# A change to a kernel

A Trainium2 kernel in raw Bass. Each change is traced through the code before it is run; then its result is given, and at the end why.

## The inputs

The reference program's inputs, by name, type and shape:

~~~text
x: float32 [64, 64, 128]
ctx_1024: float32 [64, 64, 128]
g_xattn: float32 [2]
g_ffn: float32 [2]
L0_xattn_Wq: float32 [128, 128]
L0_xattn_Wk: float32 [128, 128]
L0_xattn_Wv: float32 [128, 128]
L0_xattn_Wo: float32 [128, 128]
L0_ffn_ln1_w: float32 [2, 128]
L0_ffn_ln1_b: float32 [2, 128]
L0_ffn_ln2_w: float32 [2, 128]
L0_ffn_ln2_b: float32 [2, 128]
L0_ffn_wq: float32 [2, 128, 128]
L0_ffn_wk: float32 [2, 128, 128]
L0_ffn_wv: float32 [2, 128, 128]
L0_ffn_wo: float32 [2, 128, 128]
L0_ffn_bq: float32 [2, 128]
L0_ffn_bk: float32 [2, 128]
L0_ffn_bv: float32 [2, 128]
L0_ffn_bo: float32 [2, 128]
L0_ffn_gate_w: float32 [2, 128, 8]
L0_ffn_gate_b: float32 [2, 8]
L0_ffn_e_w1: float32 [2, 8, 128, 512]
L0_ffn_e_b1: float32 [2, 8, 512]
L0_ffn_e_w2: float32 [2, 8, 512, 128]
L0_ffn_e_b2: float32 [2, 8, 128]
L1_xattn_Wi_w: float32 [8, 384]
L1_xattn_Wi_b: float32 [8]
L1_xattn_Wf_w: float32 [8, 384]
L1_xattn_Wf_b: float32 [8]
L1_xattn_gn_w: float32 [128]
L1_xattn_gn_b: float32 [128]
L1_ffn_weight_int8: int8 [128, 128]
L1_ffn_weight_scale: float32 [128, 1]
L1_ffn_bias: float32 [128]
~~~

## The kernel

This version passes the check below. Parts that the changes do not touch are left out, as marked.

~~~python
from contextlib import ExitStack
import concourse.bass as bass
from concourse import mybir
P = 128
NSEQ, SEQ, D = 64, 64, 128
TOK = NSEQ * SEQ
NT = TOK // P
SPT = P // SEQ
HEADS, HD = 16, 8
MH, MHD = 8, 16
NE, DFF = 8, 512
CH = DFF // P
BLK = 512
NB = TOK // BLK
# ... lines 15 to 21 stand in the diff
CHT = NT // NCH
QW = QT * P
TURN = P
# ... lines 25 to 46 left out
def seen(eng, sem, value):
    if isinstance(value, int) and value <= 0:
        return
    eng.wait_ge(sem, value)
# ... lines 51 to 73 left out
def chained(eng, segments, hooks=(), n=NT, unroll=4):
# ... lines 75 to 78 left out
    def at(i):
# ... lines 80 to 108 left out
def build(nc, A, out):
    with ExitStack() as ctx:
        def sb(name, shape, dt=F32):
            return ctx.enter_context(nc.sbuf_tensor(name, shape, dt))
# ... lines 113 to 116 left out
        def tile(buf, t):
            return buf[:, bass.ds(t * P, P)]
# ... lines 119 to 121 left out
        inner, h_t = inner_all[:, 0:TOK], h_all[:, 0:TOK]
# ... lines 123 to 131 left out
        wg_t = sb("wg_t", [P, 2, 2 * MH])
# ... lines 133 to 136 left out
        rowb = sb("rowb", [P, 5 * D + 20])
        tg = sb("tg", [P, 4])
        coef = sb("coef", [P, 4])
# ... lines 140 to 149 stand in the diff
        block_ones = sb("block_ones", [P, P])
        block_tri = sb("block_tri", [P, P])
        delta = sb("delta", [P, MH, SEQ])
# ... lines 153 to 157 left out
        before = sb("before", [NSEQ, NSEQ])
# ... lines 159 to 173 left out
        xcts = sb("xcts", [P, 2, 2, P])
        xts, cts = xcts[:, :, 0, :], xcts[:, :, 1, :]
        ctx_in = sb("ctx_in", [P, 2, D])
# ... lines 177 to 184 stand in the diff
        rowmax = sb("rowmax", [P, 2, HEADS])
        work = sb("work", [P, 2 * CH * BLK])
        wraw = work[:, 2048:2560].rearrange("p (k d) -> p k d", k=4)
        hx = work[:, 0:2 * BLK].rearrange("p (b n) -> p b n", b=2)
        onehot_b = work[:, :].rearrange("p (b j n) -> p b j n", b=4, n=P)
        tw1s = work[:, 0:2 * DFF].rearrange("p (b n) -> p b n", b=2)
# ... lines 191 to 197 stand in the diff
        shifted = work[:, 0:2048].rearrange("p (b n) -> p b n", b=2)
        probs = work[:, 2048:4096].rearrange("p (b n) -> p b n", b=2)
        w1s = work[:, 0:2 * DFF].rearrange("p (b n) -> p b n", b=2)
# ... lines 201 to 205 left out
        recip = sb("recip", [P, 2, HEADS])
# ... lines 207 to 270 left out
        ps_s = psum("ps_s", 1024)
        ps_t = psum("ps_t", 1024)
# ... lines 273 to 275 left out
        ps_v = psum("ps_v", 512)
        x_d = nc.dram_tensor("x_rows", (TOK, D), F32, kind="Internal").ap()
        y_d = nc.dram_tensor("y_rows", (YROWS, D), F32, kind="Internal").ap()
# ... lines 279 to 285 stand in the diff
        rows_ps rows_added
        xg_tr cg_tr xg_sb cg_sb gates_ps gates_sb gate_link gexp_ready gln_ready
        csum_ps avec_ready adiag_ready a_ready d_ready ctil_ready qcopy_ready col_ready sum_ready cent_ready sqsum_ready gained negmd_ready emd_ready
# ... lines 289 to 291 left out
        S = {n: sem(n) for n in names.split()}
# ... lines 293 to 301 left out
        CH_CROSS, CH_EARLY, CH_LATE, CH_PRE0, CH_SELF1, CH_PRE1, CH_MLSTM, CH_NORM1 = range(8)
        AT_MEANS, AT_ROOT, AT_RSTD = NT - 2, NT - 1, NT
        AT_MEANS2, AT_ROOT2, AT_RSTD2 = NT + 7, NT + 8, NT + 9
        ATT = {"x": 0, 0: NT, 1: 2 * NT, "m": 3 * NT}
        TB = {"x": 0, 0: NT, 1: 2 * NT}
        UPD = {"x": 0, 0: NT, 1: 4 * NT, "m": 5 * NT}
# ... lines 308 to 336 left out
        for name, at in row_loads:
# ... lines 338 to 345 left out
        for name, at in (("g_xattn", R_G), ("g_ffn", R_G + 2)):
# ... lines 347 to 364 left out
        def _(sp):
# ... lines 366 to 369 left out
            def late_loads():
                for dst, src in small_loads:
                    sp.dma_start(dst, src).then_inc(S["late_loaded"], 16)
                sp.dma_start(b2b[:, :, :], A["L0_ffn_e_b2"][0:1, :, :].to_broadcast([P, NE, D])
                             ).then_inc(S["b2b_loaded"], 16)
            def ctx_load(base):
                def fn(t, par):
                    if isinstance(t, int) and t == 2:
                        late_loads()
                    seen(sp, S["ctx_used"], base + t - 1)
                    sp.dma_start(ctx_in[:, par, :], ctx_v[bass.ds(t, 1), :, :].rearrange("a p d -> p (a d)")
                                 ).then_inc(ctx_loaded[par], 16)
# ... lines 382 to 402 left out
            sp.wait_ge(S["x_updated"], UPD[0] + NT + 2 * NT)
# ... lines 404 to 421 left out
        def _(pool):
            n = [0]
            def fresh(ins):
                n[0] += 1
                ins.then_inc(S["pool_const"], 1)
                pool.wait_ge(S["pool_const"], n[0])
            def select(ap, pattern, base, mult, cmp=ALU.is_ge, fill=0.0):
                fresh(pool.affine_select(out=ap, in_=ap, compare_op=cmp, fill=fill, base=base,
                                         pattern=pattern, channel_multiplier=mult))
            fresh(pool.memset(ident[:, :], 0.0))
            select(ident[:, :], [[-1, P]], 0, 1, ALU.not_equal, 1.0)
            fresh(pool.memset(ones_row[:, :], 1.0))
            CONSTS.append(n[0])
            def head_mask(buf, hh, hd, width, rows_):
                for part_no in range(P // rows_):
                    part = buf[part_no * rows_:(part_no + 1) * rows_, :, :]
                    fresh(pool.memset(part, 1.0))
                    select(part, [[-hd, hh], [0, width]], 0, 1)
                    select(part, [[hd, hh], [0, width]], hd - 1, -1)
            fresh(pool.memset(vst[:, :, :, :, :, :], 0.0))
            for half in range(2):
# ... lines 443 to 452 stand in the diff
                    select(part, [[0, 8], [-1, SEQ]], 0, 1, ALU.is_ge, NEG)
                fresh(pool.memset(ones_b[:, :], 1.0))
                fresh(pool.memset(lower[:, :], 1.0))
                select(lower[:, :], [[1, P]], -1, -1)
                fresh(pool.iota(col_no[:, :], pattern=[[1, P]], base=0, channel_multiplier=0,
                                allow_small_or_imprecise_dtypes=True))
                fresh(pool.iota(turn_col[:, :], pattern=[[1, NTURN]], base=0, channel_multiplier=0,
                                allow_small_or_imprecise_dtypes=True))
                fresh(pool.iota(row_no[:, :], pattern=[[P, NT]], base=0, channel_multiplier=1,
                                allow_small_or_imprecise_dtypes=True))
                fresh(pool.iota(turn_no[:, :, :], pattern=[[1, NTURN], [0, NE]], base=0, channel_multiplier=0,
                                allow_small_or_imprecise_dtypes=True))
                fresh(pool.memset(sum_a[:, :, :], 0.0))
# ... lines 466 to 471 left out
            def other_constants():
# ... lines 473 to 494 left out
                select(before[:, :], [[1, NSEQ]], -1, -1)
                fresh(pool.memset(ones_seq[:, :], 1.0))
                fresh(pool.iota(place_no[:, :], pattern=[[1, PLACES]], base=0, channel_multiplier=0,
                                allow_small_or_imprecise_dtypes=True))
                fresh(pool.iota(pair_no[:, :, :], pattern=[[1, NQUAD], [0, NE]], base=0, channel_multiplier=0,
                                allow_small_or_imprecise_dtypes=True))
                fresh(pool.iota(dump_col[:, :], pattern=[[0, NQUAD], [SEQ, QUAD]], base=TOK, channel_multiplier=0,
                                allow_small_or_imprecise_dtypes=True))
                fresh(pool.iota(col_off[:, :], pattern=[[0, NQUAD], [-SEQ, QUAD]], base=-TOK, channel_multiplier=SEQ,
                                allow_small_or_imprecise_dtypes=True))
                fresh(pool.memset(inner_all[:, TOK:TOK + QN], 0.0))
                fresh(pool.memset(h_all[:, TOK:TOK + QN], 0.0))
                CONSTS.append(n[0])
# ... lines 508 to 518 stand in the diff
                    if l == 0:
                        pool.wait_ge(S["inner_ready"], t + 1)
                    else:
                        pool.wait_ge(S["xn_ready"], SELF1 + t + 1)
                    pool.tensor_tensor(tile(inner, t), tile(inner, t), obias[:, l, :], ALU.add
                                       ).then_inc(S["bias_added"], 1)
                return fn
# ... lines 526 to 560 left out
            pool.wait_ge(S["pre_sb"], 2 * NB)
            pipeline(pool, [(0, quad_rows), (1, second_weights)], NQUAD, 2)
            def query_copy(t, par):
                seen(pool, S["scores_ready"], ATT["m"] + t - 1)
                pool.tensor_copy(qts[:, par, :], h_t[:, bass.ds(t * P, P)]).then_inc(S["qcopy_ready"], 1)
# ... lines 566 to 580 left out
            pool.wait_ge(S["xg_sb"], NB)
# ... lines 582 to 597 left out
        def _(act):
            for dst, src in first_loads:
                act.dma_start(dst, src).then_inc(S["weights_loaded"], 16)
            k = [0]
            def copied(dst, src):
                k[0] += 1
                act.wait_ge(S["setup_t"], k[0])
                nc.scalar.copy(dst, src).then_inc(S["setup_copied"], 1)
# ... lines 606 to 609 left out
            def take_over(t):
# ... lines 611 to 615 left out
                for dst, src in moves.get(t, ()):
                    nc.scalar.copy(dst, src).then_inc(S["setup_copied"], 1)
            def evac_t(base, l, vk, both):
                def fn(t, par):
                    act.wait_ge(S["xt_ready"], TB[base] + t + 1)
                    if vk is None:
                        if isinstance(t, int):
                            take_over(t)
                        i = nc.scalar.copy(xcts[:, par, :, :].rearrange("p a k -> p (a k)"), ps_x[:, 0:2 * P])
                    else:
                        i = nc.scalar.activation(xts[:, par, :], ps_x[:, 0:P], ACT.Identity,
                                                 bias=vec(vk + 1, l), scale=vec(vk, l))
                    i.then_inc(S["xts_ready"], 1)
                return fn
            def evac_qkv(base, l):
                def fn(t, par, slot):
                    act.wait_ge(S["proj_ready"], ATT[base] + t + 1)
                    seen(act, S["scores_ready"], ATT[base] + t - 1)
                    dst = kts[:, par, :, :].rearrange("p s k -> p (s k)")
                    if l is None:
                        nc.scalar.copy(dst, ps_a[:, P:2 * P]).then_inc(S["k_ready"], 1)
                    else:
                        nc.scalar.activation(dst, ps_a[:, P:2 * P], ACT.Identity, bias=vec(5, l)
                                             ).then_inc(S["k_ready"], 1)
                    if l is None:
                        nc.scalar.copy(qts[:, par, :], ps_a[:, 0:P]).then_inc(S["qk_ready"], 1)
                    else:
                        nc.scalar.activation(qts[:, par, :], ps_a[:, 0:P], ACT.Identity, bias=vec(4, l)
                                             ).then_inc(S["qk_ready"], 1)
                    for g in range(2):
                        h_ = slice(64 * g, 64 * g + 64)
                        i = nc.scalar.copy(vst[h_, slot, :, :, g, 0:HD],
                                           ps_a[h_, 2 * P:3 * P].rearrange("p (s j d) -> p s j d", s=SPT, d=HD))
                    i.then_inc(S["vbd_ready"], 1)
                return fn
            def exp_step(base):
                def fn(t, par):
                    act.wait_ge(S["shifted_ready"], ATT[base] + t + 1)
                    nc.scalar.activation(probs[:, par, :], shifted[:, par, :], ACT.Exp, scale=HD ** -0.5
                                         ).then_inc(S["probs_ready"], 1)
                return fn
            def evac_pt(base):
                def fn(t, par):
                    act.wait_ge(S["pt_ready"], ATT[base] + t + 1)
                    nc.scalar.copy(probs_t[:, par, :], ps_t[:, :]).then_inc(S["pts_ready"], 1)
                return fn
            def evac_yt(base):
                def fn(t, par):
                    act.wait_ge(S["yt_ready"], ATT[base] + t + 1)
                    nc.scalar.copy(yts[:, par, :], ps_v[:, P:2 * P]).then_inc(S["yts_ready"], 1)
                return fn
            def inner_step(t, par):
                nc.scalar.activation(tile(inner, t), tile(x_res, t), ACT.Identity, bias=nbias[:, bass.ds(t, 1)],
                                     scale=rstd[:, bass.ds(t, 1)]).then_inc(S["inner_ready"], 1)
# ... lines 670 to 673 left out
            def pre_affine(g):
                act.wait_ge(S["pre_tr"], g + 1)
                seen(act, S["logits_ps"], g - 1)
                nc.scalar.activation(hx[:, g % 2, :], (ps_x, ps_a)[g % 2][:, :], ACT.Identity, bias=vec(3, 0),
                                     scale=vec(2, 0)).then_inc(S["pre_sb"], 1)
            def seq_affine(g):
                act.wait_ge(S["pre_tr"], NB + g + 1)
                nc.scalar.activation(h_t[:, g * BLK:(g + 1) * BLK], (ps_x, ps_a)[g % 2][:, :], ACT.Identity,
                                     bias=vec(3, 1), scale=vec(2, 1)).then_inc(S["pre_sb"], 1)
            def turn_affine(t, par):
                act.wait_ge(S["turn_tr"], t + 1)
                nc.scalar.activation(txs[:, par, :], (ps_x, ps_a)[par][:, 0:TURN], ACT.Identity, bias=vec(3, 0),
                                     scale=vec(2, 0)).then_inc(S["turn_x"], 1)
# ... lines 687 to 692 left out
            def row_std(k, a=0, b=NT, twice=False):
                act.wait_ge(S["vare_ready"], k + 1)
                n_ = 2 if twice else 1
                nc.scalar.activation(stds[:, 0:n_, a:b], vares[:, 0:n_, a:b], ACT.Sqrt).then_inc(S["std_ready"], 1)
# ... lines 697 to 714 left out
            def first_weights(t, par):
                seen(act, S["quad_hid"], t - 1)
                e = act.value_load(expert_of[0:1, bass.ds(t, 1)], min_val=0, max_val=NE - 1)
                nc.scalar.copy(w1s[:, par, :].unsqueeze(1), w1[:, bass.ds(e, 1), :])
# ... lines 719 to 721 left out
            def quad_gelu(t, par):
                act.wait_ge(S["quad_hid"], t + 1)
                seen(act, S["quad_out"], t - 1)
                for c in range(CH):
                    i = nc.scalar.activation(gels[:, par, c * QN:(c + 1) * QN], (ps_s, ps_t)[par][:, c * QN:(c + 1) * QN],
                                             ACT.Gelu, bias=b1s[:, par, c:c + 1])
                i.then_inc(S["quad_gelu"], 1)
# ... lines 729 to 738 stand in the diff
            nc.scalar.activation(gtmp[:, :, :], gtmp[:, :, :], ACT.Exp).then_inc(S["gexp_ready"], 1)
            act.wait_ge(S["gexp_ready"], 1)
            nc.scalar.activation(gtmp[:, :, :], gtmp[:, :, :], ACT.Ln, bias=1.0).then_inc(S["gln_ready"], 1)
            def keys(t, par):
                seen(act, S["scores_ready"], ATT["m"] + t - 1)
                for h in range(4):
                    i = nc.scalar.activation(km16[:, par, :, h, :], inner[:, bass.ds(t * P, P)].rearrange("p (s k) -> p s k", s=SPT),
                                             ACT.Copy, scale=kmask4[:, h, 0:1])
                i.then_inc(S["kbd_ready"], 1)
            def decay_exp(t, par):
                act.wait_ge(S["shifted_ready"], ATT["m"] + t + 1)
                seen(act, S["ctil_ready"], t - 1)
                nc.scalar.activation(probs[:, par, 0:512], shifted[:, par, 0:512], ACT.Exp).then_inc(S["d_ready"], 1)
            def evac_ctil(t, par):
                act.wait_ge(S["pt_ready"], ATT["m"] + t + 1)
                nc.scalar.copy(probs_t[:, par, 0:512], (ps_a, ps_x)[par][:, :]).then_inc(S["pts_ready"], 1)
            def copy_col(t, par):
                act.wait_ge(S["o_ready"], ATT["m"] + t + 1)
# ... lines 757 to 763 left out
            act.wait_ge(S["cg_sb"], NB)
            pipeline(act, [(8, copy_col), (9, square), (6, evac_ctil), (3, decay_exp), (2, keys)])
            act.wait_ge(S["negmd_ready"], 1)
            nc.scalar.activation(csum[:, :, :], csum[:, :, :], ACT.Exp, scale=-1.0).then_inc(S["emd_ready"], 1)
            act.wait_ge(S["gve_ready"], 1)
            nc.scalar.activation(gtmp[:, :, :], lsig[:, :, :], ACT.Sqrt, scale=1.0 / MHD).then_inc(S["gstd_ready"], 1)
            row_std(CH_NORM1)
            act.wait_ge(S["nbias_ready"], 3)
            for t in range(NT):
                nc.scalar.activation(tile(inner, t), tile(x_res, t), ACT.Identity, bias=nbias[:, t:t + 1],
                                     scale=rstd[:, t:t + 1]).then_inc(S["xn_ready"], 1)
# ... lines 775 to 787 left out
        def _(pe):
            pe.wait_ge(S["pool_const"], CONSTS[0])
            pe.wait_ge(S["weights_loaded"], 16 * len(first_loads))
            def mm(o, a, b, start=True, stop=True):
                return nc.tensor.matmul(o, a, b, start=start, stop=stop, skip_group_check=True)
# ... lines 793 to 795 left out
            mm(ps_v[:, 0:20], ones_row[:, :], rows[:, 512:532]).then_inc(S["setup_t"], 1)
            pe.wait_ge(S["setup_copied"], 2)
            def setup_piece(t):
                seat = ps_x[:, 2 * P:4 * P]
                if t == 3:
                    pe.wait_ge(S["dve_setup"], 2)
                    nc.tensor.transpose(seat[:, 0:78], vecs[:, :], ident[0:78, 0:78])
                    mm(seat[:, 80:96], wg_raw[:, 0, :], ident[0:16, 0:16])
                    mm(seat[:, 96:112], wg_raw[:, 1, :], ident[0:16, 0:16], True, False)
                    mm(seat[:, 96:112], wg_raw[:, 2, :], ident[0:16, 0:16], False, True)
                    nc.tensor.transpose(seat[:, P:2 * P], w8f[:, :], ident[:, :])
                elif t in (4, 5):
                    mm(seat, ones_row[:, :], rows[:, (t - 4) * 256:(t - 3) * 256])
                elif t == 6:
                    for l in range(LAYERS):
                        mm(seat[:, l * D:(l + 1) * D], vec(6, l).to_broadcast([P, P]), wself[:, l, 3, :], True, False)
                        mm(seat[:, l * D:(l + 1) * D], ones_row[:, :], rows[:, R_BO + l * D:R_BO + (l + 1) * D],
# ... lines 813 to 818 stand in the diff
            def transposes(base, nbase):
                def fn(t, par):
# ... lines 821 to 826 stand in the diff
                w = (lambda k: wx[:, k, :]) if l is None else (lambda k: wself[:, l, k, :])
                def fn(t, par):
                    pe.wait_ge(S["xts_ready"], TB[base] + t + 1)
                    src = xts[:, par, :] if l is not None else cts[:, par, :]
                    mm(ps_a[:, P:2 * P], w(1), src)
                    mm(ps_a[:, 0:P], w(0), xts[:, par, :])
                    wv = w(2).rearrange("p (j g d) -> p g j d", g=2, d=HD)
                    for s in range(SPT):
                        for g in range(2):
                            at = 2 * P + s * SEQ
                            i = mm(ps_a[64 * g:64 * g + 64, at:at + SEQ].rearrange("p (j d) -> p j d", d=HD),
# ... lines 838 to 858 stand in the diff
                def fn(t, par):
                    pe.wait_ge(S["probs_ready"], ATT[base] + t + 1)
                    for j in range(HEADS // 2):
                        i = nc.tensor.transpose(ps_t[:, j * P:(j + 1) * P], probs[:, par, j * P:(j + 1) * P], ident[:, :])
                    i.then_inc(S["pt_ready"], 1)
                return fn
            def weigh(base):
                def fn(t, par, slot):
                    pe.wait_ge(S["pts_ready"], ATT[base] + t + 1)
                    for j in range(HEADS // 2):
                        for s in range(SPT):
                            i = mm(ps_o[64 * s:64 * s + 64, j * 2 * (HD + 1):(j + 1) * 2 * (HD + 1)],
                                   probs_t[:, par, j * P + s * SEQ:j * P + (s + 1) * SEQ],
                                   vst[:, slot, s, j, :, :].rearrange("p g d -> p (g d)"))
                    i.then_inc(S["o_ready"], 1)
                return fn
            def transpose_y(base):
                def fn(t, par):
                    pe.wait_ge(S["y_ready"], ATT[base] + t + 1)
                    nc.tensor.transpose(ps_v[:, P:2 * P], y[:, par, :], ident[:, :]).then_inc(S["yt_ready"], 1)
                return fn
            def out_project(base, l):
                def fn(t, par):
                    pe.wait_ge(S["yts_ready"], ATT[base] + t + 1)
                    mm(ps_v[:, 0:D], yts[:, par, :], wx[:, 3, :] if l is None else wself[:, l, 3, :]
                       ).then_inc(S["outp_ready"], 1)
# ... lines 885 to 893 stand in the diff
                for q in range(SUB):
                    i = nc.tensor.transpose((ps_x, ps_a)[g % 2][:, q * P:(q + 1) * P], tile(h_t, g * SUB + q), ident[:, :])
                i.then_inc(S["pre_tr"], 1)
            def seq_transpose(g):
                pe.wait_ge(S["xn_ready"], PRE1 + (g + 1) * SUB)
                seen(pe, S["pre_sb"], NB + g - 1)
                for q in range(SUB):
# ... lines 901 to 903 left out
            def pre_logits(g):
                pe.wait_ge(S["pre_sb"], g + 1)
                for q in range(SUB):
# ... lines 907 to 909 left out
            def ranks():
# ... lines 911 to 913 left out
                mm(ps_x[:, 0:NT * NE], ones_b[:, :], m).then_inc(S["rank_ps"], 1)
# ... lines 915 to 951 left out
            pe.wait_ge(S["hmean_ready"], NB)
            mm(ps_a[0:NSEQ, 0:NE], hmean[:, :], gatew[:, 1, :]).then_inc(S["seqlog_ready"], 1)
            pe.wait_ge(S["route_link"], ROUTE_AT(1, ROUTE_COUNTS))
            mm(ps_a[0:NSEQ, 0:NE], before[:, :], counts[:, :])
            mm(ps_a[:, NE:2 * NE], ones_seq[:, :], counts[:, :]).then_inc(S["place_ps"], 1)
# ... lines 957 to 960 left out
            mm(ps_x[:, 2 * PLACES:2 * PLACES + NSEQ], b2w[:, :], cw_t[:, :]).then_inc(S["place_ps"], 1)
# ... lines 962 to 984 left out
            for b in range(NB):
                seen(pe, S["rows_added"], b - 1)
                for k in range(SUB):
                    c = (b * SUB + k) * P
                    i = nc.tensor.transpose(ps_s3[:, b % 2, k * P:(k + 1) * P], inner[:, c:c + P], ident[:, :])
                i.then_inc(S["rows_ps"], 1)
            def context_group(g):
                pe.wait_ge(ctx_loaded[g % 2], 8 * NT + 16 * (g // 2 + 1))
                seen(pe, S["cg_sb"], g - 1)
                for q in range(SUB):
                    i = nc.tensor.transpose((ps_o, ps_v)[g % 2][:, q * P:(q + 1) * P], ctx4[:, g % 2, q, :], ident[:, :])
                i.then_inc(S["cg_tr"], 1)
            def x_group(g):
                pe.wait_ge(S["xn_ready"], MLSTM + (g + 1) * SUB)
                seen(pe, S["xg_sb"], g - 1)
                for q in range(SUB):
# ... lines 1001 to 1011 stand in the diff
               rows[:, R_GI:R_GI + 16].unsqueeze(1).to_broadcast([1, NT, 16]), True, False)
# ... lines 1013 to 1021 stand in the diff
               ).then_inc(S["csum_ps"], 1)
            pe.wait_ge(S["avec_ready"], 1)
            def decay_step(t, par):
                pe.wait_ge(S["adiag_ready"], t + 1)
                seen(pe, S["shifted_ready"], ATT["m"] + t - 1)
                a = ps_t[:, par * 512:(par + 1) * 512]
                mm(a, identb[:, :], causal[:, :, :].rearrange("p a b -> p (a b)"), True, False)
                mm(a, block_ones[:, :], adiag[:, par, :, :].rearrange("p a b -> p (a b)"), False, True
                   ).then_inc(S["a_ready"], 1)
            def scores16(t, par):
                pe.wait_ge(S["qcopy_ready"], t + 1)
                pe.wait_ge(S["kbd_ready"], ATT["m"] + t + 1)
                seen(pe, S["ctil_ready"], t)
                pe.sem_inc(S["scores_begun"], 1)
                for s in range(SPT):
                    for r in range(2):
                        h_ = slice(64 * r, 64 * r + 64)
                        i = mm(ps_s3[64 * s:64 * s + 64, r, 0:4 * SEQ], qts[h_, par, s * SEQ:(s + 1) * SEQ],
                               km16[h_, par, s, :, :].rearrange("p h k -> p (h k)"))
                i.then_inc(S["scores_ready"], 1)
# ... lines 1042 to 1048 left out
            def weigh16(t, par):
                pe.wait_ge(S["pts_ready"], ATT["m"] + t + 1)
# ... lines 1051 to 1063 left out
            mm(ps_v[:, 0:1], ones_row[:, :], am1[:, 0:1]).then_inc(S["scale_ps"], 1)
# ... lines 1065 to 1079 left out
        def _(dve):
            V = nc.vector
            def sums_step(src, need=None, base=0):
                def sums(t, par):
                    if need:
                        dve.wait_ge(S[need], base + t + 1)
                    V.bn_stats(stats[:, bass.ds(t, 1), :].rearrange("p a s -> p (a s)"), tile(src, t)
                               ).then_inc(S["bn_done"], 1)
                return sums
# ... lines 1089 to 1118 left out
            def norm_step(src, base, tb, scale):
                def fn(t, par):
                    if isinstance(t, int):
                        seen(dve, S["xt_ready"], TB[tb] + t - 1)
                    V.tensor_scalar(xn[:, par, :], tile(src, t), mean[:, bass.ds(t, 1)], scale[:, bass.ds(t, 1)],
                                    ALU.subtract, ALU.mult).then_inc(S["xn_ready"], 1)
                return fn
            def shift_step(base):
                def fn(t, par):
                    dve.wait_ge(S["scores_ready"], ATT[base] + t + 1)
                    s3 = ps_s[:, :].rearrange("p (h k) -> p h k", k=SEQ)
                    V.tensor_reduce(rowmax[:, par, :], s3, AXX, ALU.max).then_inc(S["max_ready"], 1)
                    dve.wait_ge(S["max_ready"], ATT[base] + t + 1)
                    V.tensor_tensor(shifted[:, par, :].rearrange("p (h k) -> p h k", k=SEQ), s3,
                                    rowmax[:, par, :].unsqueeze(2).to_broadcast([P, HEADS, SEQ]), ALU.subtract
                                    ).then_inc(S["shifted_ready"], 1)
                return fn
            def y_step(base):
                def fn(t, par):
                    dve.wait_ge(S["o_ready"], ATT[base] + t + 1)
                    o3_ = ps_o[:, 0:HEADS * (HD + 1)].rearrange("p (h d) -> p h d", h=HEADS)
                    V.reciprocal(recip[:, par, :].unsqueeze(2), o3_[:, :, HD:HD + 1]).then_inc(S["recip_ready"], 1)
                    dve.wait_ge(S["recip_ready"], ATT[base] + t + 1)
                    V.tensor_tensor(y[:, par, :].rearrange("p (h d) -> p h d", h=HEADS), o3_[:, :, 0:HD],
                                    recip[:, par, :].unsqueeze(2).to_broadcast([P, HEADS, HD]), ALU.mult
                                    ).then_inc(S["y_ready"], 1)
                return fn
            def add_step(base, dst, scale):
                def fn(t, par):
                    dve.wait_ge(S["outp_ready"], ATT[base] + t + 1)
                    if base != "x":
                        dve.wait_ge(S["bias_added"], base * NT + t + 1)
                    V.scalar_tensor_tensor(tile(dst, t), ps_v[:, 0:D], scale, tile(dst, t), ALU.mult, ALU.add
# ... lines 1152 to 1160 stand in the diff
                    k[0] += 1
                    i.then_inc(S["route_link"], 1)
                    dve.wait_ge(S["route_link"], k[0])
                r = slice(0, rows_)
                lg, c1, c2 = logits[r, 0:n, :], cw[r, 0:n, :], oneh[r, 0:n, :]
                def wide(v):
                    return v[r, 0:n].unsqueeze(2).to_broadcast([rows_, n, NE])
# ... lines 1168 to 1196 left out
            def seq_norm(g):
                if g >= 2:
                    dve.wait_ge(S["pre_tr"], NB + g - 1)
# ... lines 1200 to 1203 left out
            def seq_sum(g):
                dve.wait_ge(S["pre_sb"], NB + g + 1)
# ... lines 1206 to 1208 left out
            def top_step():
                dve.wait_ge(S["logits_ps"], NB)
# ... lines 1211 to 1260 left out
            def turn_weights(t, par, slot_):
# ... lines 1262 to 1267 left out
                V.tensor_copy(tw1s[:, par, :].unsqueeze(1), w1[:, bass.ds(e, 1), :]).then_inc(S["turn_w1"], 1)
# ... lines 1269 to 1275 left out
            def combine(t):
                V.scalar_tensor_tensor(tile(inner, t), tile(y_first, t), tw1[:, t:t + 1], tile(inner, t),
                                       ALU.mult, ALU.add).then_inc(S["x_updated"], 1)
            def combine_second(t):
                dve.wait_ge(S["x_updated"], UPD[0] + NT + 2 * (t // 4 * 4) + min(4, NT - t // 4 * 4) + t % 4)
                V.scalar_tensor_tensor(tile(inner, t), tile(y_second, t), tw2[:, t:t + 1], tile(inner, t),
                                       ALU.mult, ALU.add).then_inc(S["x_updated"], 1)
# ... lines 1283 to 1300 left out
            dve.wait_ge(S["x_updated"], UPD[0] + NT)
# ... lines 1302 to 1318 left out
            for q in range(0, NT, 4):
# ... lines 1320 to 1324 left out
                for t in range(q, q + 4):
                    dve.wait_ge(S["x_updated"], UPD[0] + NT + 2 * q + 4 + t - q + 1)
# ... lines 1327 to 1329 left out
            dve.wait_ge(S["x_updated"], UPD[1] + NT)
# ... lines 1331 to 1398 left out
            dve.wait_ge(S["rows_added"], NB)
# ... lines 1400 to 1407 left out
            def m_bias(g):
                dve.wait_ge(S["xn_ready"], MLSTM + (g + 1) * SUB)
# ... lines 1410 to 1419 left out
            V.tensor_copy(gates[:, :, :].rearrange("p t n -> p (t n)"), ps_t[:, 0:NT * 16]).then_inc(S["gates_sb"], 1)
# ... lines 1421 to 1430 left out
            def decay_shift(t, par):
                dve.wait_ge(S["a_ready"], t + 1)
                a3 = ps_t[:, par * 512:(par + 1) * 512].rearrange("p (h k) -> p h k", k=SEQ)
                V.tensor_reduce(maxes[:, bass.ds(t, 1), :].rearrange("p a h -> p (a h)"), a3, AXX, ALU.max
                                ).then_inc(S["max_ready"], 1)
                dve.wait_ge(S["max_ready"], ATT["m"] + t + 1)
                seen(dve, S["d_ready"], t - 1)
                V.tensor_tensor(shifted[:, par, 0:512].rearrange("p (h k) -> p h k", k=SEQ), a3,
                                maxes[:, bass.ds(t, 1), :].rearrange("p a h -> p (a h)").unsqueeze(2).to_broadcast([P, MH, SEQ]),
                                ALU.subtract).then_inc(S["shifted_ready"], 1)
            def ctil_step(t, par):
                dve.wait_ge(S["d_ready"], t + 1)
                dve.wait_ge(S["scores_ready"], ATT["m"] + t + 1)
# ... lines 1444 to 1461 left out
            def head_norms():
# ... lines 1463 to 1469 left out
                dve.wait_ge(S["shifted_ready"], ATT["m"] + NT)
# ... lines 1471 to 1485 left out
                dve.wait_ge(S["xb_ready"], NB)
                w = CHUNK * D
                for q in range(NCHUNK):
# ... lines 1489 to 1491 left out
                    V.tensor_tensor(x_res[:, q * w:(q + 1) * w], x_res[:, q * w:(q + 1) * w], h_t[:, q * w:(q + 1) * w], ALU.add
                                    ).then_inc(S["x_updated"], 1)
            head_norms()
            dve.wait_ge(S["x_updated"], UPD["m"] + NCHUNK)
# ... lines 1496 to 1499 left out
            for q in range(NCH):
                dve.wait_ge(S["xn_ready"], NORM1 + (q + 1) * CHT)
                part = inner[:, q * CHT * D:(q + 1) * CHT * D]
                V.tensor_reduce(ends[:, 0, q:q + 1], part, AXX, ALU.min).then_inc(S["fin_link"], 1)
                V.tensor_reduce(ends[:, 1, q:q + 1], part, AXX, ALU.max).then_inc(S["fin_link"], 1)
# ... lines 1505 to 1554 left out
~~~

## The check

Each version is built for the chip and then run in the instruction-level simulator with its race detector on. The run must end, and the outputs must be finite and agree with the reference within bounds. A version can fail by a data race, a semaphore race, a deadlock, NaN or inf, wrong values, a read of memory that it has not written, or a refusal by the build. The simulator fills memory that was never written with NaN and refuses most reads of bytes that still belong to an earlier tile.

## Change 1, to the kernel above

~~~diff
--- before.py
+++ after.py
@@ -15,7 +15,8 @@
 SUB = BLK // P
 LAYERS = 2
 L_SCORES, L_WEIGH, L_OUT = 4, 5, 6
-KM_HEADS = 8
+GROUPS = 4
+HPG = HEADS // GROUPS
 VBUFS = 4
 QT = 2
 NCH = 4
@@ -140,10 +141,11 @@
         b2b = sb("b2b", [P, NE, D])
         ident = sb("ident", [P, P])
         identb = sb("identb", [P, P], BF16)
+        ident_seqs = sb("ident_seqs", [P, SPT, SEQ], BF16)
         ones_row = sb("ones_row", [1, P])
         lower = sb("lower", [P, P], BF16)
         ones_b = sb("ones_b", [P, P], BF16)
-        kmask = sb("kmask", [P, 8, SEQ])
+        kmask = sb("kmask", [P, HPG, SEQ])
         kmask4 = sb("kmask4", [P, 4, SEQ])
         vmask16 = sb("vmask16", [P, SPT * MH, MHD])
         causal = sb("causal", [P, 8, SEQ], BF16)
@@ -177,8 +179,8 @@
         ctx_dup = sb("ctx_dup", [P, 2, SPT, D])
         qts = sb("qts", [P, 2, P])
         kts = sb("kts", [P, 2, SPT, SEQ])
-        kbd = sb("kbd", [P, 2, 8, P])
-        km = kbd[:, :, :, :].rearrange("p b a n -> p b (a n)").rearrange("p b (s h k) -> p b s h k", s=SPT, h=8)
+        kbd = sb("kbd", [P, 2, HPG, P])
+        km = kbd[:, :, :, :].rearrange("p b a n -> p b (a n)").rearrange("p b (s h k) -> p b s h k", s=SPT, h=HPG)
         vst = sb("vst", [P, VBUFS, SPT, HEADS // 2, 2, HD + 1])
         obias = sb("obias", [P, LAYERS, D])
         vbd16 = sb("vbd16", [P, 2, SPT, MH, MHD + 1])
@@ -191,7 +193,7 @@
         tw2s = work[:, 2 * DFF:6 * DFF].rearrange("p (b n) -> p b n", b=4)
         xw = work[:, 0:2 * BLK].rearrange("p (b n) -> p b n", b=2)
         ctx4 = work[:, 2 * BLK:4 * BLK].rearrange("p (b a d) -> p b a d", b=2, a=SUB)
-        km16 = kbd[:, :, 0:4, :].rearrange("p b a n -> p b (a n)").rearrange("p b (s h k) -> p b s h k", s=SPT, h=4)
+        km16 = kbd[:, :, :, :].rearrange("p b a n -> p b (a n)").rearrange("p b (s h k) -> p b s h k", s=SPT, h=4)
         txs = work[:, 6 * DFF:6 * DFF + 2 * TURN].rearrange("p (b n) -> p b n", b=2)
         ty = work[:, 7 * DFF:7 * DFF + XBUFS * D].rearrange("p (b n) -> p b n", b=XBUFS)
         y_first, y_second = h_all[:, 0:TOK], w12[:, 0:TOK]
@@ -279,7 +281,7 @@
         ps_s3 = ps_s[:, :].rearrange("p (r n) -> p r n", r=2)
         names = """weights_loaded b2b_loaded ffn_w_loaded pool_const setup_t setup_copied dve_setup
         bn_done stat_link vare_ready std_ready rstd_ready xn_ready xt_ready xts_ready ctx_used
-        scores_begun proj_ready k_ready qk_ready kbd_ready vbd_ready scores_ready max_ready shifted_ready probs_ready
+        scores_begun half_scored proj_ready k_ready qk_ready kbd_ready vbd_ready scores_ready max_ready shifted_ready probs_ready
         pt_ready pts_ready yt_ready yts_ready o_ready recip_ready y_ready outp_ready x_updated bias_added
         pre_tr pre_sb logits_ps logits_sb route_link route_exp mask_ready rank_ps slot_link onehots_ready inv_used rows_known xa_stored turn_tr turn_x turn_w1 turn_w2 turn_hid turn_gelu turn_out turn_y first_added xg0_loaded xg1_loaded xg2_loaded xg3_loaded y0_stored y1_stored y2_stored y3_stored in0_loaded in1_loaded in2_loaded in3_loaded hmean_ready seqlog_ready
         place_ps place_link tables_ready w1s_ready w2s_ready hs_ready quad_hid quad_gelu quad_out quad_added
@@ -443,10 +445,14 @@
                 for slot in range(VBUFS):
                     fresh(pool.memset(vst[half * 64:(half + 1) * 64, slot, :, :, half, HD:HD + 1], 1.0))
             CONSTS.append(n[0])
-            head_mask(kmask, KM_HEADS, HD, SEQ, KM_HEADS * HD)
+            head_mask(kmask, HPG, HD, SEQ, HPG * HD)
             def routing_constants():
                 fresh(pool.memset(identb[:, :], 0.0))
                 select(identb[:, :], [[-1, P]], 0, 1, ALU.not_equal, 1.0)
+                fresh(pool.memset(ident_seqs[:, :, :], 0.0))
+                for half in range(2):
+                    part = ident_seqs[half * 64:(half + 1) * 64, :, :]
+                    select(part, [[0, SPT], [-1, SEQ]], 0, 1, ALU.not_equal, 1.0)
                 fresh(pool.memset(causal[:, :, :], 0.0))
                 for half in range(2):
                     part = causal[half * 64:(half + 1) * 64, :, :]
@@ -508,11 +514,10 @@
             def kbd_step(base):
                 def fn(t, par):
                     pool.wait_ge(S["qk_ready"], base + t + 1)
-                    for g in range(SPT):
-                        i = pool.tensor_tensor(km[:, par, g, :, :],
-                                               kts[:, par, g:g + 1, :].to_broadcast([P, 8, SEQ]),
-                                               kmask[:, :, :], ALU.mult)
-                    i.then_inc(S["kbd_ready"], 1)
+                    pool.tensor_tensor(km[:, par, :, :, :],
+                                       kts[:, par, :, :].unsqueeze(2).to_broadcast([P, SPT, HPG, SEQ]),
+                                       kmask[:, :, :].unsqueeze(1).to_broadcast([P, SPT, HPG, SEQ]), ALU.mult
+                                       ).then_inc(S["kbd_ready"], 1)
                 return fn
             def bias_step(l):
                 def fn(t, par):
@@ -729,10 +734,11 @@
             act.wait_ge(S["ffn_w_loaded"], 16 * 4)
             act.wait_ge(S["tables_ready"], 1)
             pipeline(act, [(2, quad_gelu), (0, first_weights)], NQUAD, 2)
-            row_std(CH_MLSTM)
             for g in range(NB):
                 act.wait_ge(S["cg_tr"], g + 1)
                 nc.scalar.copy(inner[:, g * BLK:(g + 1) * BLK], (ps_o, ps_v)[g % 2][:, :]).then_inc(S["cg_sb"], 1)
+            row_std(CH_MLSTM)
+            for g in range(NB):
                 act.wait_ge(S["xg_tr"], g + 1)
                 nc.scalar.copy(h_t[:, g * BLK:(g + 1) * BLK], (ps_x, ps_a)[g % 2][:, :]).then_inc(S["xg_sb"], 1)
             act.wait_ge(S["gate_link"], 1)
@@ -813,6 +819,7 @@
                            False, True)
             def ctx_transpose(base):
                 def fn(t, par):
+                    seen(pe, S["xts_ready"], TB[base] + t)
                     pe.wait_ge(ctx_loaded[par], arrived(t, par, 16))
                     nc.tensor.transpose(ps_x[:, P:2 * P], ctx_in[:, par, :], ident[:, :]).then_inc(S["ctx_used"], 1)
                 return fn
@@ -821,6 +828,8 @@
                     if base == "x" and isinstance(t, int):
                         setup_piece(t)
                     pe.wait_ge(S["xn_ready"], nbase + t + 1)
+                    if base != "x":
+                        pe.wait_ge(S["xts_ready"], TB[base] + t)
                     nc.tensor.transpose(ps_x[:, 0:P], xn[:, par, :], ident[:, :]).then_inc(S["xt_ready"], 1)
                 return fn
             def project(base, l):
@@ -838,21 +847,30 @@
                                    src[:, s * SEQ:(s + 1) * SEQ], wv[:, g, :, :])
                     i.then_inc(S["proj_ready"], 1)
                 return fn
+            def score_products(t, par, turned, masked):
+                for u in range(GROUPS):
+                    q, r, at = (u + turned) % SPT, u // 2, u % 2 * HPG * SEQ
+                    h_ = slice(32 * u, 32 * u + 32)
+                    yield mm(ps_s3[64 * q:64 * q + 64, r, at:at + HPG * SEQ], qts[h_, par, q * SEQ:(q + 1) * SEQ],
+                             km[h_, par, q, :, :].rearrange("p h k -> p (h k)"), not masked, True)
             def scores(base, masked):
                 def fn(t, par):
                     pe.wait_ge(S["kbd_ready"], ATT[base] + t + 1)
                     seen(pe, S["shifted_ready"], ATT[base] + t)
                     pe.sem_inc(S["scores_begun"], 1)
-                    for s in range(SPT if masked else 0):
-                        for r in range(2):
-                            h_ = slice(64 * r, 64 * r + 64)
-                            mm(ps_s3[64 * s:64 * s + 64, r, :], identb[h_, h_],
-                               causal[h_, :, :].rearrange("p a b -> p (a b)"), True, False)
-                    for s in range(SPT):
-                        for r in range(2):
-                            h_ = slice(64 * r, 64 * r + 64)
-                            i = mm(ps_s3[64 * s:64 * s + 64, r, :], qts[h_, par, s * SEQ:(s + 1) * SEQ],
-                                   km[h_, par, s, :, :].rearrange("p h k -> p (h k)"), not masked, True)
+                    for r in range(2 if masked else 0):
+                        h_ = slice(64 * r, 64 * r + 64)
+                        mm(ps_s3[:, r, :], ident_seqs[h_, :, :].rearrange("p s q -> p (s q)"),
+                           causal[h_, :, :].rearrange("p a b -> p (a b)"), True, False)
+                    for i in score_products(t, par, 0, masked):
+                        i.then_inc(S["half_scored"], 1)
+                return fn
+            def other_scores(base, masked):
+                def fn(t, par):
+                    pe.wait_ge(S["half_scored"], GROUPS * (ATT[base] + t + 1))
+                    pe.sem_inc(S["scores_begun"], 1)
+                    for i in score_products(t, par, 1, masked):
+                        pass
                     i.then_inc(S["scores_ready"], 1)
                 return fn
             def transpose_probs(base):
@@ -885,9 +903,10 @@
                 return fn
             def attention(base, l, nbase):
                 return [(L_SCORES, scores(base, l is not None)),
+                        (1, ctx_transpose(base)) if l is None else None, (1, transposes(base, nbase)),
+                        (L_SCORES, other_scores(base, l is not None)),
                         (L_OUT, transpose_y(base)), (L_WEIGH, transpose_probs(base)),
-                        (2, project(base, l)), (1, ctx_transpose(base)) if l is None else None,
-                        (1, transposes(base, nbase)), (L_OUT, out_project(base, l)), (L_WEIGH, weigh(base), VBUFS)]
+                        (2, project(base, l)), (L_OUT, out_project(base, l)), (L_WEIGH, weigh(base), VBUFS)]
             def pre_transpose(g):
                 pe.wait_ge(S["xn_ready"], PRE0 + (g + 1) * SUB)
                 seen(pe, S["pre_sb"], g - 1)
@@ -1001,11 +1020,13 @@
                     i = nc.tensor.transpose((ps_x, ps_a)[g % 2][:, q * P:(q + 1) * P], xw[:, g % 2, q * P:(q + 1) * P],
                                             ident[:, :])
                 i.then_inc(S["xg_tr"], 1)
-            def gates_group(g):
+            def context_gates(g):
                 pe.wait_ge(S["cg_sb"], g + 1)
+                for t in range(g * SUB, (g + 1) * SUB):
+                    mm(ps_t[:, t * 16:(t + 1) * 16], tile(inner, t), wg_t[:, 1, :], False, False)
+            def x_gates(g):
                 pe.wait_ge(S["xg_sb"], g + 1)
                 for t in range(g * SUB, (g + 1) * SUB):
-                    mm(ps_t[:, t * 16:(t + 1) * 16], tile(inner, t), wg_t[:, 1, :], False, False)
                     i = mm(ps_t[:, t * 16:(t + 1) * 16], tile(h_t, t), wg_t[:, 0, :], False, True)
                 return i
             mm(ps_t[:, 0:NT * 16].rearrange("p (t n) -> p t n", n=16), ones_row[:, :],
@@ -1013,9 +1034,13 @@
             for g in range(NB + 1):
                 if g < NB:
                     context_group(g)
+                if g:
+                    context_gates(g - 1)
+            for g in range(NB + 1):
+                if g < NB:
                     x_group(g)
                 if g:
-                    i = gates_group(g - 1)
+                    i = x_gates(g - 1)
             i.then_inc(S["gates_ps"], 1)
             pe.wait_ge(S["gate_link"], 2)
             mm(ps_v[:, 0:NT * MH], block_tri[:, :], lsig[:, :, :].rearrange("p t h -> p (t h)")
@@ -1152,9 +1177,9 @@
                                            ).then_inc(S["x_updated"], 1)
                 return fn
             def attention(base, src, dst, nbase, norm, scale):
-                return [(L_OUT, y_step(base)), (1, norm_step(src, nbase, base, norm)),
-                        (L_SCORES, shift_step(base)), (L_OUT + 1, sums_step(dst, "x_updated", UPD[base])),
-                        (L_OUT, add_step(base, dst, scale))]
+                return [(L_OUT, y_step(base)), (L_SCORES, shift_step(base)),
+                        (L_OUT + 1, sums_step(dst, "x_updated", UPD[base])), (L_OUT, add_step(base, dst, scale)),
+                        (0, norm_step(src, nbase, base, norm))]
             def best_two(rows_, n, l):
                 k = [ROUTE_AT(l, 0)]
                 def link(i):
~~~

### Trace

1. The hunks in order.
- Constants: `KM_HEADS` goes; `GROUPS = 4`, `HPG = 4` come in.
- New bf16 `ident_seqs` [128, 2, 64]; `kmask` shrinks to [128, 4, 64].
- `kbd` shrinks to [128, 2, 4, 128]; `km` has h=4.
- `km16` now views all of `kbd`.
- New semaphore `half_scored`.
- `head_mask(kmask, 4, 8, 64, 32)`; pool fills `ident_seqs` in `routing_constants`.
- `kbd_step` becomes one broadcast `tensor_tensor`.
- ACT: all `cg` copies, then `row_std(CH_MLSTM)`, then all `xg` copies.
- `ctx_transpose` and `transposes` gain waits on `xts_ready`.
- Scores split into `scores` and `other_scores`, K=32 row tiles into `ps_s3`; mask matmuls use `ident_seqs`.
- PE `attention` reordered.
- `gates_group` split into `context_gates` and `x_gates`, two loops.
- DVE `attention` reordered; `norm_step` moves from lag 1 to lag 0, at the end.

2. Shapes and masks. `km` per par holds 4·128 = 512 = s2·h4·k64, and `km16` is the same view as before in size. `head_mask` with `rows_` = 32 makes four parts; on each, the selects keep local partition p where p − 8h ≥ 0 and 7 + 8h − p ≥ 0, so h = p//8 in 0..3. This takes the channel index as local to the slice, which `causal`'s halves with base 0 also need. Group u, head h is head 4u+h. Its column is r·512 + (u%2)·256 + h·64 = (4u+h)·64 for u=0..3: 0, 256, 512, 768. The layout seen by `shift_step` is unchanged. `kbd_step` is partition plus three free dims, SBUF only, legal for GpSimd.

3. Mask matmul. `ident_seqs[p, s, q]` is 1 where p − q = 0 per half, so lhsT is [64, 128] and output row s·64+q gets `causal[q]`. Output is [128, 512] fp32, one bank. r=0 and r=1 are different row tiles and write different banks. Values match the old four matmuls.

4. Row tiles in one bank × quadrant? With `turned` = 0: u=0 q=0 r=0 columns 0:256; u=1 q=1 r=0 columns 256:512; u=2 q=0 r=1; u=3 q=1 r=1. The two writes in each bank sit on partitions 0:64 and 64:128, different quadrants. With `turned` = 1: u=0 q=1, u=1 q=0, u=2 q=1, u=3 q=0. So bank 0, partitions 0:64, is written by row tile 0 in the first half and row tile 1 in the second. The Trainium skill's page "PSUM — Partial Sum Buffer" states that different row tiles of one tiling mode writing one bank × quadrant together raise a collision, and it quotes the vendor's wider rule per bank. Between halves, `pe.wait_ge(S["half_scored"], GROUPS * (ATT[base] + t + 1))` closes it: base "x", t=0 needs 4; t=31 needs 128; base 0, t=0 needs 132, matching 4 increments per trip, each on the matmul itself.

5. Within one half, u=0 and u=1 share bank 0 with no wait, in different quadrants. By the measured bank × quadrant rule this is clean; by the per-bank vendor wording it is a conflict. The passing lines `ps_s3[64*s:..., r, :]` put row tile r only in bank r, so they do not settle it. This stays a possible conflict.

6. Mask matmul against the following products, masked layers. The mask for r=0 uses row tile partitions 0:64 and writes all 128 partitions of bank 0. Mask r=1 (rows 64:128) follows, then u=0 (rows 0:32, bank 0, partitions 0:64) and u=1 (rows 32:64, bank 0, partitions 64:128). Their rows lie inside the mask's rows 0:64, so the array rows overlap; likewise u=2, 3 (rows 64:96, 96:128) inside mask r=1's rows, bank 1. The tile start of u=1 (32) and u=3 (96) differs from the mask's (0, 64), and no semaphore lies between. The measured collision is for row tiles of one tiling mode; for overlapping tiles of different size the Trainium skill does not say. The page "TensorE: Matmul & The Clock Gate" states that matmuls start and end in program order. A second possible conflict, not shown certain.

7. Written-bits. Unmasked: every product has `start=True`; a second-half start clears bits over the first half's columns but not data, and nothing accumulates afterwards. Masked: the mask matmul sets bits over the whole bank, products add once each. Correct sums.

8. `scores_begun` now gets two increments per trip, in `scores` and `other_scores`, against one before; `scores16` still adds one. No printed line waits on it, and the diff changes no such wait. If an omitted line waits on it by count, it would pass early; those lines are left out. `scores_ready` still counts one per trip.

9. `ps_x` reuse. Transposes for tile t now come before `project` of tile t−1 in the same step, so the old implicit wait on `xts_ready` t is gone. `seen(pe, S["xts_ready"], TB[base] + t)` in `ctx_transpose` restores it for "x", ahead of `setup_piece` and the transpose; `pe.wait_ge(S["xts_ready"], TB[base] + t)` does for self layers: base 0, t=0 waits 32, t=31 waits 63. `take_over` copies precede the `xts_ready` copy on ACT and complete in its FIFO. Evac t−1 needs only `xt_ready` t, from the prior step, so no PE self-block.

10. `xcts` reuse. `evac_t` t writes slot t%2 after `xt_ready` t+1. `project(t−2)`, which reads that slot, is issued one step earlier on PE than transpose t, and matmuls end in order, so it is done.

11. `xn` reuse. `norm_step` at step i writes tile i, last in the step. For int t it waits `xt_ready` TB+t−1, transpose t−2. For register t the guard is implicit: `y_step` of tile i−6 waits `o_ready` from `weigh`, last in PE step i, after the transpose of tile i−1 in step i. That covers slot reuse. Cycle test: PE step i+1 needs `xn_ready` i+1 from DVE step i, which needs only PE step i; DVE `shift_step` i−4 needs `other_scores` of step i, whose preceding transpose needs DVE step i−1. No loop. In `chained` the next segment's lag-0 norm may overlap a tail or a hook on statistics; those lines are left out.

12. mLSTM gates. PE: context groups and `context_gates` need `cg_sb`, which ACT now gives before `row_std`; ACT's copy g needs `cg_tr` g+1. No cycle. ACT's first write of `inner` no longer follows `row_std`. It follows `cg_tr`, issued after PE's `rows_ps` transposes of `inner`, so those reads are over; `seen(pe, S["rows_added"], b - 1)` covers only up to 6. DVE's rows step waits `rows_ps` and appears to read `ps_s3`; its lines are left out. `ps_t` accumulation: bias start, then context, then x adds, all without start; sums hold. `x_group` 0 follows all context work, `xw` and `ctx4` are disjoint.

13. Weighing. No fault is certain on the printed lines. Possible ones are the same-bank row tiles in steps 5 and 6, the early `inner` copy in step 12 and an unseen `scores_begun` wait, all races. The riskiest new access is the second-half score product into a bank × quadrant that another row tile wrote, closed by the `half_scored` wait. The forecast is a pass, with moderate confidence.

Verdict before the run: it passes the check (chance of passing: 57 in 100).

### Result

The version passed the check. It also gave the right result on a Trainium2 chip.

## Why change 1 passed

A near version failed with a data race:

~~~text
PsumBankConflict: PSUM bank conflict (core 0): PE WRITE(ps_s) and the earlier PE WRITE(ps_s) both use PSUM bank 0, partitions 64-95, and nothing orders them: the earlier instruction is PE instruction #25 and engine PE is only synchronized with PE instructions through #15. PSUM collision: two Tensor Engine matmuls from different row tiles (stationary operands at SBUF partitions 32 and 0, tiling mode 32x64) write the same PSUM bank quadrant (partitions 64-127 and 64-127) without ordering. The PE array runs different row tiles of one tiling mode concurrently; on trn2 this is NRT error 1004 (PSUM_COLLISION) at 4 or more fp32 columns per matmul and silently wrong sums at 1-2 columns.
[cut]
~~~

From that version to this one (the hunks that bear on the fault; 4 others are left out):

~~~diff
--- before.py
+++ after.py
@@ -845,4 +848,10 @@
                     i.then_inc(S["proj_ready"], 1)
                 return fn
+            def score_products(t, par, turned, masked):
+                for u in range(GROUPS):
+                    q, r, at = (u + turned) % SPT, u // 2, u % 2 * HPG * SEQ
+                    h_ = slice(32 * u, 32 * u + 32)
+                    yield mm(ps_s3[64 * q:64 * q + 64, r, at:at + HPG * SEQ], qts[h_, par, q * SEQ:(q + 1) * SEQ],
+                             km[h_, par, q, :, :].rearrange("p h k -> p (h k)"), not masked, True)
             def scores(base, masked):
                 def fn(t, par):
@@ -854,10 +863,13 @@
                         mm(ps_s3[:, r, :], ident_seqs[h_, :, :].rearrange("p s q -> p (s q)"),
                            causal[h_, :, :].rearrange("p a b -> p (a b)"), True, False)
-                    for turned in range(2):
-                        for u in range(GROUPS):
-                            s, r, at = (u + turned) % SPT, u // 2, u % 2 * HPG * SEQ
-                            h_ = slice(32 * u, 32 * u + 32)
-                            i = mm(ps_s3[64 * s:64 * s + 64, r, at:at + HPG * SEQ], qts[h_, par, s * SEQ:(s + 1) * SEQ],
-                                   km[h_, par, s, :, :].rearrange("p h k -> p (h k)"), not masked, True)
+                    for i in score_products(t, par, 0, masked):
+                        i.then_inc(S["half_scored"], 1)
+                return fn
+            def other_scores(base, masked):
+                def fn(t, par):
+                    pe.wait_ge(S["half_scored"], GROUPS * (ATT[base] + t + 1))
+                    pe.sem_inc(S["scores_begun"], 1)
+                    for i in score_products(t, par, 1, masked):
+                        pass
                     i.then_inc(S["scores_ready"], 1)
                 return fn
@@ -892,7 +904,8 @@
             def attention(base, l, nbase):
                 return [(L_SCORES, scores(base, l is not None)),
+                        (1, ctx_transpose(base)) if l is None else None, (1, transposes(base, nbase)),
+                        (L_SCORES, other_scores(base, l is not None)),
                         (L_OUT, transpose_y(base)), (L_WEIGH, transpose_probs(base)),
-                        (2, project(base, l)), (1, ctx_transpose(base)) if l is None else None,
-                        (1, transposes(base, nbase)), (L_OUT, out_project(base, l)), (L_WEIGH, weigh(base), VBUFS)]
+                        (2, project(base, l)), (L_OUT, out_project(base, l)), (L_WEIGH, weigh(base), VBUFS)]
             def pre_transpose(g):
                 pe.wait_ge(S["xn_ready"], PRE0 + (g + 1) * SUB)
~~~

The weak place is `ps_s3`. The scores now run as four row tiles of 32 partitions, and `r = u // 2` puts two of them in each bank. Within one half, `q = (u + turned) % SPT` sends those two to partitions 0:64 and 64:128, so they share no quadrant. Across the halves they swap.

The near version issued all eight matmuls in a row under `for turned in range(2)`. Its message names bank 0, output partitions 64-127 and stationary partitions 32 and 0. Those match `turned` 0, u=1 (columns 256:512) and `turned` 1, u=0 (columns 0:256). The columns are disjoint, but the bank and quadrants are the same.

The message states the rule, and the Trainium skill's page "PSUM — Partial Sum Buffer" agrees: different row tiles of one tiling mode writing one bank × quadrant collide unless software orders them. With 256 columns this is error 1004 on trn2 (no chip run of the near version is shown).

`pe.wait_ge(S["half_scored"], GROUPS * (ATT[base] + t + 1))` closes it. Each first-half matmul carries its own increment, four per trip, so the wait needs 4, 128 and 132 at "x" t=0, "x" t=31 and layer 0 t=0. The next trip's first half waits on `shifted_ready`, which follows `scores_ready`. The kernel before the change kept row tile r in bank r alone.

The trace in hindsight. Step 4 decided it. Step 11 is false in "last in PE step i, after the transpose of tile i−1": with `L_WEIGH` = 5, tile i−6 is weighed in PE step i−1, after the transpose of tile i−2. That transpose is the slot's last reader, so the guard holds.

Steps 8, 11 and 12 rested on left-out lines, and step 9 took ACT's queue order as completion order. The pass clears the doubts of steps 5, 6, 8 and 12 for the checker only. The chip run gave the right result with the unguarded writes of steps 5 and 6 in place.

To carry over. When a change splits a matmul into more row tiles, list bank and output partitions for each one. Check that any two row tiles of one tiling mode meeting in a bank × quadrant have between them a wait that covers the earlier matmul (fed by an increment on it or on a later matmul) or an explicit drain.
